# Three graph-attention layers with layer norms and typed node and edge projections

A Trainium2 kernel in raw Bass, and a series of changes to it. Each change is traced through the code, then its result is given.

The kernel runs a dense pass over the node rows in NS blocks and threads three attention layers over the gathered source and target rows between and beside those blocks. SP stages and stores row chunks of CH = 7 columns per partition, in two halves of stg, std_, st3 and done_rows; Pool gathers rows, PE transposes and multiplies into PSUM banks, and ACT and DVE evacuate and compute. Much of the work beside a dense block is spread over its slots by pieces, which SP, ACT and DVE each call on their own. For a layer's finish, DVE divides message sums into stg, takes statistics, normalises, and SP stores the chunk to table[l + 1]. Every engine runs its own program in order, and semaphores such as f_out, f_st, l_x, d_t and d_o order the engines and DMAs.

## The inputs

The reference program's inputs, by name, type and shape:

~~~text
x: float32 [50000, 128]
src: int32 [12500]
dst: int32 [12500]
edge_type_3: int32 [12500]
node_type_3: int32 [50000]
L0_gnn_W0: float32 [128, 128]
L0_gnn_a_src0: float32 [4, 32]
L0_gnn_a_dst0: float32 [4, 32]
L0_gnn_b0: float32 [128]
L0_gnn_W1: float32 [128, 128]
L0_gnn_a_src1: float32 [4, 32]
L0_gnn_a_dst1: float32 [4, 32]
L0_gnn_b1: float32 [128]
L0_gnn_W2: float32 [128, 128]
L0_gnn_a_src2: float32 [4, 32]
L0_gnn_a_dst2: float32 [4, 32]
L0_gnn_b2: float32 [128]
L0_gnn_ln0_g: float32 [128]
L0_gnn_ln0_b: float32 [128]
L0_gnn_ln1_g: float32 [128]
L0_gnn_ln1_b: float32 [128]
L1_gnn_W_e: float32 [3, 128, 128]
L1_gnn_b_e: float32 [3, 128]
L1_gnn_W_n: float32 [3, 128, 512]
L1_gnn_b_n: float32 [3, 128]
~~~

## The kernel

This version passes the check below. Parts that the changes do not touch are left out, as marked.

~~~python
from contextlib import ExitStack
import concourse.bass as bass
from concourse import mybir
ALU = mybir.AluOpType
ACT = mybir.ActivationFunctionType
AX_X = mybir.AxisListType.X
F32 = mybir.dt.float32
I32 = mybir.dt.int32
BF16 = mybir.dt.bfloat16
P = 128
EPS = 1e-5
NEG_SLOPE = 0.2
BIG = 1.0e30
SKIP = 1000000
class Steps:
    def __init__(self, eng, sem):
        self.eng, self.sem, self.base, self.c, self.i, self.per = eng, sem, 0, 0, 0, 0
        self.due = eng.alloc_register("due")
    def enter(self, i, per):
        self.i, self.per, self.c = i, per, 0
    def loop(self, bodies, per):
        self.base, self.c = self.base + self.c, 0
        def leave():
            self.base, self.i, self.per, self.c = self.base + bodies * per, 0, 0, 0
        return leave
    def wait(self, sem, value, first=None):
        if first and not isinstance(value, int):
            self.eng.reg_mov(self.due, value)
            value = self.due
            self.eng.wait_ge(*first)
        self.eng.wait_ge(sem, value)
    def mark(self, ins):
        ins.then_inc(self.sem, 1)
        self.c += 1
        return self.base + self.i * self.per + self.c
    def until(self, mark, first=None):
        self.wait(self.sem, mark, first)
    def did(self, ins, first=None):
        ins.then_inc(self.sem, 1)
        self.c += 1
        self.wait(self.sem, self.base + self.i * self.per + self.c, first)
def run(eng, body, lo, hi, peel=()):
    i = lo
# ... lines 44 to 56 left out
def build(nc, a, out):
    x, src, dst = a["x"], a["src"], a["dst"]
    etype, ntype = a["edge_type_3"], a["node_type_3"]
    W = [a[f"L0_gnn_W{l}"] for l in range(3)]
    A_S = [a[f"L0_gnn_a_src{l}"] for l in range(3)]
    A_D = [a[f"L0_gnn_a_dst{l}"] for l in range(3)]
    B = [a[f"L0_gnn_b{l}"] for l in range(3)]
    LN = [(a[f"L0_gnn_ln{l}_g"], a[f"L0_gnn_ln{l}_b"]) for l in range(2)]
    WE, BE, WN, BN = a["L1_gnn_W_e"], a["L1_gnn_b_e"], a["L1_gnn_W_n"], a["L1_gnn_b_n"]
    N, D = x.shape
    E = src.shape[0]
    H, C = A_S[0].shape
    K3 = WE.shape[0]
    assert D == P and H * C == P and K3 == 3
    G, Q = 4, 4
    R = G * Q
    SB = P * R
    NS = -(-N // SB)
    LAST = NS - 1
    T = -(-E // P)
    CH = 7
    assert T % (2 * CH) == 0
    IT = T // (2 * CH)
    TU = 2 * CH
    FULL = E // T
    TAIL = E - FULL * T
    assert FULL == P - 1 and 0 < TAIL < T
    WA = P + 2 * H + 1
    assert N % (NS * R) == 0 and N // (NS * R) <= P
    MB = [0, 4, 10]
    PRE, MS, FS = 3, 2, 2
    NM = 2 * IT
    first = [PRE]
    for l in range(3):
        first.append(first[l] + 3 + MS + FS)
    assert first[3] == NS - 1
    SOFTMAX = {0: 0, 1: 1, 3: 2, 4: 3, 6: 4, 7: 5, 9: 6, 10: 7}
    TRIPS = {1: 0, 2: 1, 4: 2, 5: 3, 8: 4, 10: 5}
    EXPS = 7
    SLOTS = 5 * Q
    def pieces(slot, n, part=0, parts=1, slots=SLOTS):
        k, all_ = part * slots + slot, parts * slots
        return range(n * k // all_, n * (k + 1) // all_) if slot < slots else ()
    LAYERS = 3 * Q
    table = [nc.dram_tensor(f"target_rows_{l}", (T * P, D), F32).ap() for l in range(4)]
    src0 = nc.dram_tensor("source_x_rows", (T * P, D), F32).ap()
    hdd = nc.dram_tensor("target_h_rows", (T * P, D), F32).ap()
    edge_of = nc.dram_tensor("edge_of_node", (N, 1), I32).ap()
    def chunks(ap):
        return ap.rearrange("(p c r) d -> c p (r d)", p=P, r=CH)
    def sblocks(ap):
        return ap[0:LAST * SB, :].rearrange("(i p r) d -> i p (r d)", p=P, r=R)
    def tail_block(ap):
        return ap[N - SB:N, :].rearrange("(p r) d -> p (r d)", r=R)
    with ExitStack() as ctx:
        def sb(name, shape, dt=F32):
            return ctx.enter_context(nc.sbuf_tensor(name, shape, dt))
        def sem(name):
            return ctx.enter_context(nc.semaphore(name))
# ... lines 116 to 119 left out
        bank = ctx.enter_context(nc.psum_tensor("bank", [P, 8, 512], F32))
# ... lines 121 to 129 left out
        junk = sb("junk", [P, G, D])
        stg = sb("stg", [P, TU, D])
        std_ = sb("std_", [P, TU, D])
        st3 = sb("st3", [P, TU, D])
        xt2 = sb("xt2", [P, 2, 2 * D])
        ev = sb("ev", [P, 2, D])
        NR = 4
        csm = sb("csm", [P, 8, NR * CH])
        fst6 = sb("fst6", [P, CH, 6])
        fmv = sb("fmv", [P, NR * CH, 2])
        ls = sb("ls", [P, T, 2 * H + 1])
        ld = sb("ld", [P, T, 2 * H])
        em = ls[:, :, :].rearrange("p t h -> p (t h)")[:, 0:6 * D].rearrange("p (u n) -> p u n", u=2)
        work = sb("work", [P, H * (5 * T + 1)])
        e_s, e_f, fm, ea = (work[:, k * H * T:(k + 1) * H * T].rearrange("p (h t) -> p h t", h=H) for k in range(4))
        mp = work[:, 4 * H * T:].rearrange("p (h t) -> p h t", h=H)
        done_rows = work[:, 0:TU * D].rearrange("p (t f) -> p t f", f=D)
        es = sb("es", [P, H, T])
        ep = sb("ep", [P, H, T])
        sm = sb("sm", [P, 6, H])
        smr = sb("smr", [H, 2, P])
        smo = sb("smo", [H, P + 1])
        smb = smr[:, 0, :]
        ci = sb("ci", [P, H])
        rowa = sb("rowa", [P, 2, P])
        rowt = sb("rowt", [P, 2, P])
        rowo = sb("rowo", [P, P + 1])
        cin = rowt[:, 0, :]
        dst_i = sb("dst_i", [P, 3, T], I32)
        dst_f = e_s[:, 0:3, :]
        src_i = sb("src_i", [P, T], I32)
        et_i = sb("et_i", [P, T], I32)
# ... lines 162 to 195 left out
        BO = [l * WA for l in range(3)]
        BEO = 3 * WA
        BNO = BEO + 3 * D
        BCO = [BNO + 3 * D + l * D for l in range(3)]
        BT = BNO + 6 * D
# ... lines 201 to 298 left out
        def heads(ap, t0, n):
            v = ap[:, :, bass.ds(t0, n)].rearrange("p h (t o) -> p t h o", o=1)
            return v.broadcast_to((P, n, H, C))
        block = ctx.enter_context(nc.Block())
        @block.sync
        def _(sp):
# ... lines 305 to 317 left out
            for l in range(3):
                for off in (BO[l], BCO[l]):
                    sp.dma_start(brow[:, off:off + D], B[l].rearrange("(o d) -> o d", o=1)).then_inc(s_w, 16)
            sp.dma_start(brow[:, BEO:BEO + 3 * D], BE.rearrange("(o n) d -> o (n d)", o=1)).then_inc(s_w, 16)
            sp.dma_start(brow[:, BNO:BNO + 3 * D], BN.rearrange("(o n) d -> o (n d)", o=1)).then_inc(s_w, 16)
            sp.dma_start(dx[:, :, :].rearrange("p r d -> p (r d)"), sblocks(x)[0, :, :]).then_inc(d_ld, 16)
# ... lines 324 to 332 left out
            for k in range(3):
                sp.dma_start(bias3[k:k + 1, :], bpart[:, k, :]).then_inc(s_b3, 16)
            def dense(i, beside=None):
                for slot in range(SLOTS):
                    if beside:
                        beside(slot)
                    if slot == Q - 1 and (not isinstance(i, int) or i < LAST):
                        nxt = tail_block(x) if isinstance(i, int) and i + 1 == LAST else sblocks(x)[i + 1, :, :]
                        sp.wait_ge(d_t, 4 * Q * i + Q)
                        sp.dma_start(dx[:, :, :].rearrange("p r d -> p (r d)"), nxt).then_inc(d_ld, 16)
                dest = tail_block(out) if isinstance(i, int) and i == LAST else sblocks(out)[i, :, :]
                for q in range(Q):
                    sp.wait_ge(d_o, Q * i + q + 1)
                    sp.dma_start(dest[:, q * G * D:(q + 1) * G * D],
                                 dy[:, q * G:(q + 1) * G, :].rearrange("p r d -> p (r d)")).then_inc(d_st, 16)
            def stage(buf, h):
                return buf[:, h * CH:(h + 1) * CH, :].rearrange("p r d -> p (r d)")
            def stage_rows(c, h, sems):
                sp.dma_start(stage(stg, h), rows[:, bass.ds(c * CH, CH), :].rearrange("p r d -> p (r d)"))\
                    .then_inc(sems[h], 16)
            def p1(l):
                n0 = l * T
                def stage_both(c, n, h):
                    if l:
                        sp.dma_start(stage(std_, h), chunks(table[l])[c, :, :]).then_inc(l_d[h], 16)
                        sp.wait_ge(s_g[h], 16 * CH * (l * IT + n + 1))
                        stage_rows(c, h, l_s)
# ... lines 360 to 364 left out
                def body(i):
                    for h in range(2):
                        sp.wait_ge(q_t, n0 + i * TU + (h + 1) * CH)
                        stage_both(2 * i + 2 + h, i + 1, h)
                        sp.wait_ge(q_ea, n0 + i * TU + (h + 1) * CH)
                        sp.dma_start(chunks(hdd)[2 * i + h, :, :], stage(st3, h)).then_inc(q_st[h], 16)
                if l == 0:
                    for h in range(2):
                        sp.wait_ge(s_g[h], 16 * CH * IT)
                for h in range(2):
                    stage_both(h, 0, h)
                run(sp, body, 0, IT - 1, range(IT) if l == 0 else ())
                for h in range(2):
                    sp.wait_ge(q_ea, n0 + (IT - 1) * TU + (h + 1) * CH)
                    sp.dma_start(chunks(hdd)[2 * (IT - 1) + h, :, :], stage(st3, h)).then_inc(q_st[h], 16)
            def load_h(l, c):
                if c >= 2:
                    sp.wait_ge(p3, l * NM + c - 1)
                sp.dma_start(stage(std_, c % 2), chunks(hdd)[c, :, :]).then_inc(l_h[c % 2], 16)
            def messages(l, slot, part):
                for piece in pieces(slot, 3 * NM, part, MS):
                    c, step = divmod(piece, 3)
                    if step == 2 and c + 2 < NM:
                        load_h(l, c + 2)
            def load_x(c):
                sp.dma_start(stage(std_, c % 2), chunks(table[0])[c, :, :]).then_inc(l_x[c % 2], 16)
                sp.dma_start(stage(st3, c % 2), chunks(src0)[c, :, :]).then_inc(l_x[c % 2], 16)
            def finish(l, slot, part):
                for piece in pieces(slot, 3 * NM, part, FS, LAYERS):
                    c, step = divmod(piece, 3)
                    if step:
                        continue
                    if l == 2 and c >= 2:
                        sp.wait_ge(f_v, l * NM + c - 1)
                        sp.wait_ge(f_sq, l * NM + c - 1)
                        load_x(c)
                    if c >= 2:
                        store_rows(l, c - 2)
                if part == FS - 1 and slot == SLOTS - 1:
                    for c in range(NM - 2, NM):
                        store_rows(l, c)
            def store_rows(l, c):
                sp.wait_ge(f_out, l * NM + c + 1)
                sp.dma_start(chunks(table[l + 1])[c, :, :], stage(done_rows, c % 2))\
                    .then_inc(f_st[c % 2], 16)
            def typed_messages():
                def body(i):
                    for h in range(2):
                        sp.wait_ge(v_t, i * TU + (h + 1) * CH)
                        stage_rows(2 * i + 2 + h, h, l_v)
                for h in range(2):
                    sp.wait_ge(u_st[h], IT * 16)
                    sp.wait_ge(s_g[h], 16 * CH * 4 * IT)
                    stage_rows(h, h, l_v)
                run(sp, body, 0, IT - 1)
            def typed_targets():
                def store(c, h):
                    sp.wait_ge(u_y, c + 1)
                    sp.dma_start(chunks(hdd)[c, :, :], stage(stg, h)).then_inc(u_st[h], 16)
                def body(i):
                    for h in range(2):
                        store(2 * i + h, h)
                        sp.dma_start(stage(std_, h), chunks(table[3])[2 * i + 2 + h, :, :]).then_inc(l_u[h], 16)
                for h in range(2):
                    sp.wait_ge(f_st[0], 3 * IT * 16)
                    sp.wait_ge(f_st[1], 3 * IT * 16)
                    sp.dma_start(stage(std_, h), chunks(table[3])[h, :, :]).then_inc(l_u[h], 16)
                run(sp, body, 0, IT - 1)
                for h in range(2):
                    store(2 * (IT - 1) + h, h)
            def last_rows():
                def body(i):
                    for h in range(2):
                        sp.wait_ge(w_y, 2 * i + h + 1)
                        sp.dma_start(stage(std_, h), chunks(hdd)[2 * i + 2 + h, :, :]).then_inc(l_w[h], 16)
                for h in range(2):
                    sp.wait_ge(u_st[h], IT * 16)
                    sp.dma_start(stage(std_, h), chunks(hdd)[h, :, :]).then_inc(l_w[h], 16)
                run(sp, body, 0, IT - 1)
            run(sp, dense, 0, PRE, (LAST - 1, LAST))
            for l in range(3):
                i = first[l]
                if l:
                    for h in range(2):
                        sp.wait_ge(f_st[h], 16 * l * IT)
                p1(l)
                for h in range(2):
                    sp.wait_ge(q_st[h], (l + 1) * IT * 16)
                for c in range(2):
                    load_h(l, c)
                dense(i)
                for k in range(MS):
                    dense(i + 1 + k, lambda slot: messages(l, slot, k))
                for k in range(2):
                    dense(i + 1 + MS + k)
                if l == 2:
                    sp.wait_ge(s_sv, 16 * NM)
                    sp.wait_ge(s_svd, 16 * NM)
                    for c in range(2):
                        load_x(c)
                for k in range(FS):
                    dense(i + 3 + MS + k, lambda slot: finish(l, slot, k))
            typed_targets()
            typed_messages()
            dense(NS - 1)
            last_rows()
            sp.wait_ge(d_st, 16 * Q * NS)
            sp.wait_ge(s_out, 16 * T)
        @block.gpsimd
        def _(pool):
            pool.memset(ident[:, :], 0.0).then_inc(s_id, 1)
            pool.wait_ge(s_id, 1)
            pool.affine_select(out=ident[:, :], in_=ident[:, :], compare_op=ALU.not_equal, fill=1.0,
                               base=0, pattern=[[-1, P]], channel_multiplier=1).then_inc(s_id, 1)
            for n, (part, value) in enumerate(((dst_i[96:P, :, :], SKIP), (src_i[96:P, :], 0),
                                               (et_i[96:P, :], K3), (dst_i[0:1, 1, 0:1], -1))):
                pool.wait_ge(s_id, n + 2)
                pool.memset(part, value).then_inc(s_id, 1)
            pool.wait_ge(s_id, 6)
            flat = dst[0:FULL * T].rearrange("(p t) -> p t", t=T)
# ... lines 485 to 501 left out
            pool.wait_ge(s_i, 16 * 11)
            def gather(dest, tab, idx, done, bound):
                pool.indirect_dma_start(out=dest, out_offset=None, in_=tab,
                                        in_offset=bass.IndirectOffsetOnAxis(ap=idx, axis=0),
                                        bounds_check=bound, oob_is_err=False).then_inc(done, 16)
            def gather_rows(dest, tab, idx, done, rnd, bound, keep_in=None, kept=None):
                for c in range(NM + 1):
                    if c < NM:
# ... lines 510 to 513 left out
                    if c and keep_in is not None:
                        pool.wait_ge(done[(c - 1) % 2], 16 * CH * ((c - 1) // 2 + 1))
                        pool.dma_start(keep_in.rearrange("(p t) d -> p t d", p=P)[:, (c - 1) * CH:c * CH, :],
                                       dest[:, (c - 1) * CH:c * CH, :]).then_inc(kept, 16)
            gather_rows(rows, x, src_i, s_g, 0, N - 1, src0, s_sv)
            pool.wait_ge(s_b3, 48)
# ... lines 520 to 534 left out
            for l in range(1, 4):
# ... lines 536 to 551 left out
                for h in range(2):
                    pool.wait_ge(f_st[h], 16 * l * IT)
                gather_rows(rows, table[l], pos_i, s_g, l, T * P - 1)
            pool.wait_ge(d_st, 16 * Q * NS)
# ... lines 556 to 563 left out
        def _(pe):
            pe.wait_ge(s_w, 16 * 23)
            pe.wait_ge(s_id, 2)
            for l in range(3):
# ... lines 568 to 570 left out
                pe.wait_ge(s_pd, 2 + 2 * l)
                pe.matmul(bank[:, 1, 0:2 * H], wtr, amat[:, :], start=True, stop=True).then_inc(s_ppe, 1)
            for j in range(4):
                for n in range(3):
# ... lines 575 to 579 left out
            pe.wait_ge(s_b3, 48)
            def bias(dest, off, n, times, stop=True):
                src_ = bias3[:, off:off + n]
                if times > 1:
                    src_ = src_.rearrange("k (o n) -> k o n", o=1).broadcast_to((3, times, n))
                return pe.matmul(dest, ones3[:, :], src_, start=True, stop=stop)
            def dense(i, beside=None):
                def turn(s, q):
                    if s:
                        pe.wait_ge(d_xh, i * 12 + (s - 1) * 4 + q + 1)
                    buf = dxh if s else dx
                    for j in range(G):
                        last = pe.transpose(bank[:, q, j * D:(j + 1) * D], buf[:, q * G + j, :], ident[:, :])
                    last.then_inc(d_t, 1)
# ... lines 594 to 626 left out
            def p1(l):
                n0 = l * T
                pe.wait_ge(d_sel, 8 * first[l])
                def turn(i, tt):
                    n, h = n0 + i * TU + tt, tt // CH
                    if tt % CH == 0:
                        pe.wait_ge(l_s[h], 16 * (l * IT + i + 1))
                        pe.wait_ge(l_d[h], 16 * (l * IT + i + 1))
                    pe.transpose(bank[:, tt % 2, 0:D], stg[:, tt, :], ident[:, :])
                    pe.transpose(bank[:, tt % 2, D:2 * D], std_[:, tt, :], ident[:, :]).then_inc(q_t, 1)
                def body(i):
                    turn(i, 0)
                    for tt in range(TU):
                        if tt + 1 < TU:
                            turn(i, tt + 1)
                        n = n0 + i * TU + tt
                        pe.wait_ge(q_xt, n + 1)
                        if not isinstance(n, int) or n >= 2:
                            pe.wait_ge(q_ev, n - 1)
                            pe.wait_ge(q_ea, n - 1)
                        for k in range(2):
                            o = bank[:, 2 + 2 * k + tt % 2, 0:WA]
                            bias(o, BO[l], WA, 1)
                            last = pe.matmul(o, xt2[:, tt % 2, k * D:(k + 1) * D], wall[:, l, :],
                                             start=False, stop=True, skip_group_check=True)
                        last.then_inc(q_h, 1)
                run(pe, body, 0, IT, (0,) if l == 0 else ())
            def trip(l, n):
                k, back = ((2, 0, 1)[n // 2], n % 2)
                if l == 0 and k == 2:
                    return
                pe.wait_ge(m_dve, MB[l] + n + (1 if l else -1))
                if back:
                    pe.transpose(bank[:, 7, 0:H], smb if k == 2 else smo[:, 0:P], ident[0:H, 0:H]).then_inc(m_pe, 1)
                else:
                    pe.transpose(bank[0:H, 6, 0:P], sm[:, 2 * k, :], ident[:, :])
                    pe.transpose(bank[0:H, 6, P:2 * P], sm[:, 2 * k + 1, :], ident[:, :]).then_inc(m_pe, 1)
            def softmax(l, slot):
                if slot == 0:
                    pe.wait_ge(d_sel, 8 * first[l])
                if slot in TRIPS:
                    trip(l, TRIPS[slot])
                if slot == 11:
                    pe.wait_ge(m_ci, l + 1)
# ... lines 671 to 676 left out
            def typed_messages():
                def turn(i, tt):
                    n, h = i * TU + tt, tt // CH
                    if tt % CH == 0:
                        pe.wait_ge(l_v[h], 16 * (i + 1))
                    pe.transpose(bank[:, tt % 2, 0:D], stg[:, tt, :], ident[:, :]).then_inc(v_t, 1)
                def apply(i, tt):
                    n = i * TU + tt
                    pe.wait_ge(v_xt, n + 1)
                    outs = [bank[:, 2 + tt % 2, k * D:(k + 1) * D] for k in range(3)]
                    for k, o in enumerate(outs):
                        pe.matmul(o, bias3[:, BEO + k * D:BEO + (k + 1) * D], ones3[:, :],
                                  start=(k == 0), stop=True, skip_group_check=k > 0)
                        pe.matmul(o, etm[:, k, tt:tt + 1].broadcast_to((P, D)), identb[:, :],
                                  start=False, stop=True, skip_group_check=True)
                    for k, o in enumerate(outs):
                        last = pe.matmul(o, wet[:, k * D:(k + 1) * D], xt2[:, tt % 2, 0:D],
                                         start=False, stop=True, skip_group_check=True)
                    last.then_inc(v_w, 1)
                def project(i, tt):
                    n = i * TU + tt
                    pe.wait_ge(v_m, n + 1)
                    if not isinstance(n, int) or n >= 2:
                        pe.wait_ge(v_sel, n - 1)
                    for k in range(3):
                        last = pe.matmul(bank[:, 6 + tt % 2, 0:3 * D], em[:, tt % 2, k * D:(k + 1) * D],
                                         wnt[:, 1 + k, :], start=(k == 0), stop=(k == 2))
                    last.then_inc(v_v, 1)
                def body(i):
                    turn(i, 0)
                    pe.wait_ge(v_et, i + 1)
                    for tt in range(TU + 1):
                        if tt + 1 < TU:
                            turn(i, tt + 1)
                        if tt < TU:
                            apply(i, tt)
                        if tt:
                            project(i, tt - 1)
                run(pe, body, 0, IT, (0,))
            def typed_targets():
                pe.wait_ge(d_sel, 8 * (NS - 1))
                def turn(i, tt):
                    n, h = i * TU + tt, tt // CH
                    if tt % CH == 0:
                        pe.wait_ge(l_u[h], 16 * (i + 1))
                    pe.transpose(bank[:, tt % 2, 0:D], std_[:, tt, :], ident[:, :]).then_inc(u_t, 1)
                def body(i):
                    turn(i, 0)
                    for tt in range(TU):
                        if tt + 1 < TU:
                            turn(i, tt + 1)
                        n = i * TU + tt
                        pe.wait_ge(u_xt, n + 1)
                        if not isinstance(n, int) or n >= 2:
                            pe.wait_ge(u_sel, n - 1)
                        bias(bank[:, 2 + tt % 2, 0:3 * D], BNO, 3 * D, 1)
                        pe.matmul(bank[:, 2 + tt % 2, 0:3 * D], xt2[:, tt % 2, 0:D], wnt[:, 0, :],
                                  start=False, stop=True, skip_group_check=True).then_inc(u_p, 1)
                run(pe, body, 0, IT, (0,))
            run(pe, dense, 0, PRE, (0,))
            for l in range(3):
                i = first[l]
                p1(l)
                pe.wait_ge(q_ev, (l + 1) * T)
                pe.wait_ge(q_ea, (l + 1) * T)
                dense(i, lambda slot: softmax(l, slot))
                for j in range(i + 1, i + 2 + MS):
                    dense(j)
                carry(l)
                for j in range(i + 2 + MS, first[l + 1]):
                    dense(j)
            typed_targets()
            typed_messages()
            dense(NS - 1)
            carry(3)
        @block.scalar
        def _(act):
            act.wait_ge(s_ready, 1)
            act.wait_ge(s_ms, 2)
            def turned(dest, src_, s):
                if s in (1, 2):
                    return nc.scalar.activation(dest, src_, ACT.Relu, scale=gb[:, 2 * s - 2:2 * s - 1],
                                                bias=gb[:, 2 * s - 1:2 * s])
                return nc.scalar.activation(dest, src_, ACT.Relu if s == 3 else ACT.Copy)
            def turn(i, s, q):
                act.wait_ge(d_t, i * 16 + s * 4 + q + 1)
                turned((dxt if s else dxt0)[:, q, :], bank[:, q, :], s).then_inc(d_xt, 1)
            def dense(i, beside=None, more=True):
                def sums(s, q, tile):
                    for j in range(G):
# ... lines 767 to 807 left out
            def p1(l):
                n0 = l * T
                def turn(i, tt):
                    n = n0 + i * TU + tt
                    act.wait_ge(q_t, n + 1)
                    turned(xt2[:, tt % 2, :], bank[:, tt % 2, 0:2 * D], l).then_inc(q_xt, 1)
                def body(i):
                    turn(i, 0)
                    for tt in range(TU):
                        if tt + 1 < TU:
                            turn(i, tt + 1)
                        n, h = n0 + i * TU + tt, tt // CH
                        act.wait_ge(q_h, n + 1)
                        if tt % CH == 0 and (l or not isinstance(i, int) or i):
                            act.wait_ge(q_st[h], 16 * (l * IT + i))
                        nc.scalar.activation(st3[:, tt, :], bank[:, 4 + tt % 2, 0:D], ACT.Copy)
                        nc.scalar.activation(ld[:, bass.ds(i * TU + tt, 1), :],
                                             bank[:, 4 + tt % 2, D:D + 2 * H].rearrange("p (o n) -> p o n", o=1),
                                             ACT.Copy).then_inc(q_ea, 1)
                run(act, body, 0, IT, (0,) if l == 0 else ())
            def softmax(l, slot):
                for k in range(3 if slot == EXPS else 0):
                    act.wait_ge(m_log, 3 * l + k + 1)
                    buf = (ea, e_s, e_f)[k]
                    nc.scalar.activation(buf[:, :, :], buf[:, :, :], ACT.Exp).then_inc(m_act, 1)
            def finish(l, slot, part):
                for piece in pieces(slot, 3 * NM, part, FS, LAYERS):
                    c, step = divmod(piece, 3)
                    if step == 0 and c:
                        if l == 2:
                            squares(l, c - 1)
                        deviations(l, c - 1)
                    if step == 1 and l < 2:
                        squares(l, c)
                    elif step == 1:
                        means(c)
                if part == FS - 1 and slot == LAYERS:
                    if l == 2:
                        squares(l, NM - 1)
                    deviations(l, NM - 1)
            def means(c):
                cs = slice(c % NR * CH, (c % NR + 1) * CH)
                act.wait_ge(f_src, 2 * NM + c + 1 - NR)
                act.wait_ge(f_x, c + 1)
                for j in range(CH):
                    m = c % NR * CH + j
                    last = nc.scalar.activation(st3[:, c % 2 * CH + j, :], rows[:, c * CH + j, :], ACT.Copy,
                                                accum_out=csm[:, 0, m:m + 1])
                last.then_inc(f_mean, 1)
                act.wait_ge(f_mean, 2 * c + 1)
                nc.scalar.activation(csm[:, 6, cs], csm[:, 0, cs], ACT.Copy, scale=-1.0 / D).then_inc(f_mean, 1)
            def squares(l, c):
                if l == 2:
# ... lines 861 to 877 left out
            def typed_messages():
                def turn(i, tt):
                    n = i * TU + tt
                    act.wait_ge(v_t, n + 1)
                    turned(xt2[:, tt % 2, 0:D], bank[:, tt % 2, 0:D], 0).then_inc(v_xt, 1)
                def message(i, tt):
                    n = i * TU + tt
                    act.wait_ge(v_w, n + 1)
                    nc.scalar.activation(em[:, tt % 2, :], bank[:, 2 + tt % 2, 0:3 * D], ACT.Relu).then_inc(v_m, 1)
                def copy0(i, tt):
                    n = i * TU + tt
                    act.wait_ge(v_v, n + 1)
                    if not isinstance(n, int) or n >= 2:
                        act.wait_ge(v_put, n - 1)
                    nc.scalar.activation(ev[:, tt % 2, :], bank[:, 6 + tt % 2, 0:D], ACT.Copy).then_inc(v_s0, 1)
                def body(i):
                    turn(i, 0)
                    for tt in range(TU + 1):
                        if tt + 1 < TU:
                            turn(i, tt + 1)
                        if tt < TU:
                            message(i, tt)
                        if tt:
                            copy0(i, tt - 1)
                run(act, body, 0, IT, (0,))
            def typed_targets():
                def turn(i, tt):
                    n = i * TU + tt
                    act.wait_ge(u_t, n + 1)
                    turned(xt2[:, tt % 2, 0:D], bank[:, tt % 2, 0:D], 3).then_inc(u_xt, 1)
                def body(i):
                    turn(i, 0)
                    for tt in range(TU):
                        if tt + 1 < TU:
                            turn(i, tt + 1)
                        n, h = i * TU + tt, tt // CH
                        act.wait_ge(u_p, n + 1)
                        if tt % CH == 0 and (not isinstance(i, int) or i):
                            act.wait_ge(u_st[h], 16 * i)
                        nc.scalar.activation(stg[:, tt, :], bank[:, 2 + tt % 2, 0:D], ACT.Copy).then_inc(u_s0, 1)
                run(act, body, 0, IT, (0,))
            def last_rows():
                def body(i):
                    for h in range(2):
                        hs = slice(h * CH, (h + 1) * CH)
                        act.wait_ge(w_y, 2 * i + h + 1)
                        nc.scalar.activation(st3[:, hs, :], stg[:, hs, :], ACT.Square).then_inc(w_sq, 1)
                        act.wait_ge(w_v, 2 * i + h + 1)
                        nc.scalar.activation(csm[:, 0, hs], csm[:, 0, hs], ACT.Sqrt,
                                             scale=1.0 / D, bias=eps[:, 0:1]).then_inc(w_std, 1)
                run(act, body, 0, IT)
# ... lines 929 to 949 left out
        def _(dve):
# ... lines 951 to 953 left out
            DENSE = 32
# ... lines 955 to 1027 left out
            met = (s_ms, 2)
            def dense(i, beside=None):
                if not beside:
                    st.enter(i - cut[0], DENSE)
# ... lines 1032 to 1076 left out
            def run_dense(lo, hi, peel=()):
# ... lines 1078 to 1080 left out
                leave()
            def beside(piece, n, part=0, parts=1, slots=SLOTS):
                def at(slot):
                    for c in pieces(slot, n, part, parts, slots):
# ... lines 1085 to 1088 left out
                def body(i):
                    for tt in range(TU):
                        n = n0 + i * TU + tt
                        b = bank[:, 2 + tt % 2, :].rearrange("p (o n) -> p o n", o=1)
                        dve.wait_ge(q_h, n + 1)
                        v.tensor_copy(rows[:, bass.ds(i * TU + tt, 1), :], b[:, :, 0:D])
                        v.tensor_copy(ls[:, bass.ds(i * TU + tt, 1), :], b[:, :, D:WA]).then_inc(q_ev, 1)
                run(dve, body, 0, IT)
            def softmax(l, slot):
                def lrelu(dest, a_, b_):
                    st.did(v.tensor_tensor(dest[:, :, :], a_, b_, ALU.add))
                    st.did(v.scalar_tensor_tensor(out=dest[:, :, :], in0=dest[:, :, :], scalar=NEG_SLOPE,
# ... lines 1101 to 1104 left out
                def answer(n):
                    dve.wait_ge(m_pe, MB[l] + n + (1 if l else -1))
                    if n % 2:
                        ins = v.tensor_copy(ci[:, :], bank[:, 7, 0:H])
# ... lines 1109 to 1158 left out
                if step == 4:
# ... lines 1160 to 1165 left out
                    st.did(v.tensor_tensor(ea[:, :, :], mp[:, :, 0:T], m, ALU.subtract))
                    v.tensor_tensor(ea[:, :, :], ea[:, :, :], row(negns), ALU.add).then_inc(m_log, 1)
                    v.tensor_tensor(e_s[:, :, :], e_s[:, :, :], m, ALU.subtract).then_inc(m_log, 1)
                    v.tensor_tensor(e_f[:, :, :], e_f[:, :, :], m, ALU.subtract).then_inc(m_log, 1)
                if step == 5:
                    dve.wait_ge(m_act, 3 * l + 3)
# ... lines 1172 to 1182 left out
                if step == 7:
# ... lines 1184 to 1188 left out
                    st.did(v.reciprocal(es[:, :, :], es[:, :, :]))
            def message(l, piece):
                c, part = divmod(piece, 3)
                h, ts = c % 2, slice(c * CH, (c + 1) * CH)
# ... lines 1193 to 1197 left out
                if part == 1:
                    dve.wait_ge(l_h[h], 16 * (l * IT + c // 2 + 1))
                    v.tensor_tensor(hs, hs, heads(e_f, c * CH, CH), ALU.mult).then_inc(m_own, 1)
                if part == 2:
                    dve.wait_ge(m_own, l * NM + c + 1)
# ... lines 1203 to 1223 left out
                    last = v.scalar_tensor_tensor(out=f, in0=p_of(h), scalar=cin[:, bass.ds(c + h * C, 1)],
                                                  in1=f, op0=ALU.mult, op1=ALU.add)
                return last
            def finish(l, piece):
                c, part = divmod(piece, 3)
                h = c % 2
                hs = slice(h * CH, (h + 1) * CH)
                o = stg[:, hs, :]
                if part == 0:
                    if c >= 2:
                        dve.wait_ge(f_out, l * NM + c - 1)
                    v.tensor_tensor(o.rearrange("p t (h c) -> p t h c", h=H),
                                    msg_f[:, :, c * CH:(c + 1) * CH].rearrange("p (h c) t -> p t h c", h=H),
                                    heads(es, c * CH, CH), ALU.mult).then_inc(f_o, 1)
                    return
                if part == 2:
                    if c:
                        reciprocals(l, c - 1)
                        normalise(l, c - 1)
                    return
                dve.wait_ge(f_o, l * NM + c + 1)
                if l == 2:
                    dve.wait_ge(l_x[h], 32 * (c // 2 + 1))
                    st.did(v.tensor_tensor(o, o, std_[:, hs, :], ALU.add))
                for j in range(CH):
                    last = v.bn_stats(fst6[:, j, :], o[:, j, :])
                st.did(last)
                if l * NM + c >= NR:
                    dve.wait_ge(f_src, l * NM + c + 1 - NR)
                for j in range(CH):
                    last = v.bn_aggr(fmv[:, c % NR * CH + j, :], fst6[:, j, :])
                last.then_inc(f_v, 1)
            def finishing(l, slot, part):
                beside(lambda piece: finish(l, piece), 3 * NM, part, FS, LAYERS)(slot)
                if part == FS - 1 and slot == LAYERS + 2:
                    reciprocals(l, NM - 1)
                    normalise(l, NM - 1)
            def reciprocals(l, c):
                cs = slice(c % NR * CH, (c % NR + 1) * CH)
                dve.wait_ge(f_std, l * NM + c + 1)
                v.reciprocal(csm[:, 4:6, cs], csm[:, 2:4, cs]).then_inc(f_y, 1)
            def normalise(l, c):
                dve.wait_ge(f_y, l * NM + c + 1)
                if c >= 2:
                    dve.wait_ge(f_st[c % 2], 16 * (l * IT + c // 2))
                for j in range(CH):
                    m = c % NR * CH + j
                    o = stg[:, c % 2 * CH + j, :]
                    dest = done_rows[:, c % 2 * CH + j, :]
                    last = v.tensor_scalar(dest, o, fmv[:, m, 0:1], csm[:, 4, m:m + 1], ALU.subtract, ALU.mult)
                last.then_inc(f_out, 1)
            def typed_messages():
                def select(i, tt):
                    n = i * TU + tt
                    st.wait(v_s0, n + 1, met)
                    st.did(v.copy_predicated(ev[:, tt % 2, :], ntc[:, 0, tt:tt + 1].broadcast_to((P, D)),
                                             bank[:, 6 + tt % 2, D:2 * D]), met)
                    v.copy_predicated(ev[:, tt % 2, :], ntc[:, 1, tt:tt + 1].broadcast_to((P, D)),
                                      bank[:, 6 + tt % 2, 2 * D:3 * D]).then_inc(v_sel, 1)
                    dve.wait_ge(v_sel, n + 1)
                    v.tensor_copy(msg_f[:, :, bass.ds(i * TU + tt, 1)].rearrange("p f o -> p (f o)"),
                                  ev[:, tt % 2, :]).then_inc(v_put, 1)
                def body(i):
                    DP = 1 + TU
                    st.enter(i, DP)
                    if not isinstance(i, int) or i:
                        dve.wait_ge(v_w, i * TU)
                    for k in range(K3):
                        last = v.tensor_scalar(etm[:, k, :], et_i[:, bass.ds(i * TU, TU)], float(k), -BIG,
                                               ALU.not_equal, ALU.mult)
                    last.then_inc(v_et, 1)
                    st.did(v.tensor_copy(ntc[:, :, :], ntm[:, :, bass.ds(i * TU, TU)]))
                    for tt in range(TU):
                        select(i, tt)
                    assert st.c == DP
                leave = st.loop(IT, 1 + TU)
                run(dve, body, 0, IT, (0,))
                leave()
            def typed_targets():
# ... lines 1303 to 1306 left out
                def body(i):
                    DP = 1 + TU
                    st.enter(i, DP)
                    st.did(v.tensor_copy(ntc[:, :, :], ntm[:, :, bass.ds(i * TU, TU)]))
                    for tt in range(TU):
                        n = i * TU + tt
                        st.wait(u_s0, n + 1, met)
                        for k in range(2):
                            ins = v.copy_predicated(stg[:, tt, :], ntc[:, k, tt:tt + 1].broadcast_to((P, D)),
                                                    bank[:, 2 + tt % 2, (k + 1) * D:(k + 2) * D])
                            if k == 0:
                                st.did(ins, met)
                        ins.then_inc(u_sel, 1)
                        if tt % CH == CH - 1:
                            dve.wait_ge(u_sel, n + 1)
                            chunk(tt // CH)
                    assert st.c == DP
# ... lines 1324 to 1326 left out
            def last_rows():
                def chunk(i, h):
# ... lines 1329 to 1339 left out
                    dve.wait_ge(w_sq, c + 1)
                    v.tensor_reduce(csm[:, 0, hs], st3[:, hs, :], AX_X, ALU.add).then_inc(w_v, 1)
                    dve.wait_ge(w_std, c + 1)
                    st.did(v.reciprocal(csm[:, 4, hs], csm[:, 0, hs]))
                    v.tensor_tensor(rows[:, bass.ds(c * CH, CH), :], o, bc(csm[:, 4, hs], D), ALU.mult)\
                        .then_inc(u_o, 1)
                def body(i):
                    st.enter(i, 6)
                    for h in range(2):
                        chunk(i, h)
                    assert st.c == 6
# ... lines 1351 to 1355 left out
            for l in range(3):
# ... lines 1357 to 1365 left out
                dve.wait_ge(p3, (l + 1) * NM)
                dense(i + 1 + MS, beside(lambda c: scan(a_gat, c).then_inc(s_scan, 1), C))
                carry(l, p_gat, (s_scan, 2 * l * C + C))
                dense(i + 2 + MS, beside(lambda c: fix(p_gat, c).then_inc(s_scan, 1), C))
                dve.wait_ge(s_scan, 2 * (l + 1) * C)
                for k in range(FS):
# ... lines 1372 to 1378 left out
            dve.wait_ge(v_put, T)
            dense(NS - 1, beside(lambda c: scan(lambda h: keep[:, :], c).then_inc(s_scan, 1), C))
            carry(3, lambda h: kept[:, :], (s_scan, 7 * C))
            last_rows()
_INS = ["x", "src", "dst", "edge_type_3", "node_type_3",
# ... lines 1384 to 1386 left out
def kernel(**inputs):
# ... lines 1388 to 1393 left out
    for name in _INS:
        v = _np.ascontiguousarray(inputs[name])
        arrays[f"in_{name}_dram"] = v
        aps[name] = nc.dram_tensor(f"in_{name}_dram", v.shape, _mybir.dt.from_np(v.dtype), kind="ExternalInput").ap()
    shape = inputs["x"].shape
    out = nc.dram_tensor("out_0_dram", shape, _mybir.dt.from_np(_np.dtype("float32")), kind="ExternalOutput").ap()
# ... lines 1400 to 1403 left out
~~~

## The check

Each version is built for the chip and then run in the instruction-level simulator with its race detector on. The run must end, and the outputs must be finite and agree with the reference within bounds. A version can fail by a data race (a PSUM bank conflict among them), a semaphore race, a deadlock, NaN or inf, wrong values, a read of memory that it has not written, or a refusal by the build. The simulator fills memory that was never written with NaN and refuses most reads of bytes that still belong to an earlier tile.

## Change 1, to the kernel above

~~~diff
--- before.py
+++ after.py
@@ -462,8 +462,8 @@
                     sp.wait_ge(s_svd, 16 * NM)
                     for c in range(2):
                         load_x(c)
-                for k in range(FS):
-                    dense(i + 3 + MS + k, lambda slot: finish(l, slot, k))
+                dense(i + 5, lambda slot: finish(l, slot, 0))
+                dense(i + 6, lambda slot: finish(l, slot, 1))
             typed_targets()
             typed_messages()
             dense(NS - 1)
@@ -683,13 +683,11 @@
                 def apply(i, tt):
                     n = i * TU + tt
                     pe.wait_ge(v_xt, n + 1)
-                    outs = [bank[:, 2 + tt % 2, k * D:(k + 1) * D] for k in range(3)]
-                    for k, o in enumerate(outs):
-                        pe.matmul(o, bias3[:, BEO + k * D:BEO + (k + 1) * D], ones3[:, :],
-                                  start=(k == 0), stop=True, skip_group_check=k > 0)
+                    for k in range(3):
+                        o = bank[:, 2 + tt % 2, k * D:(k + 1) * D]
+                        pe.matmul(o, bias3[:, BEO + k * D:BEO + (k + 1) * D], ones3[:, :], start=True, stop=True)
                         pe.matmul(o, etm[:, k, tt:tt + 1].broadcast_to((P, D)), identb[:, :],
                                   start=False, stop=True, skip_group_check=True)
-                    for k, o in enumerate(outs):
                         last = pe.matmul(o, wet[:, k * D:(k + 1) * D], xt2[:, tt % 2, 0:D],
                                          start=False, stop=True, skip_group_check=True)
                     last.then_inc(v_w, 1)
~~~

This change writes SP's two finishing dense calls out with literal indices and makes PE's typed apply run all three matmuls of one slice before the next, each slice opening with start=True. Two things are to be checked: whether no slice still has accumulation pending when a later start=True clears its bank's written-bits, and whether i + 5 and i + 6 equal the blocks that MS and FS give.

Each `o` is 128 columns of `bank[:, 2 + tt % 2, ...]`, so the three slices fill 384 of the 512 fp32 columns of one bank. The Trainium skill's page "PSUM — Partial Sum Buffer" states that an opening matmul clears the written-bits of the whole bank on the quadrants it writes, and leaves the data standing. When slice 1 opens, slice 0 has already received its bias, `etm` and `wet` matmuls, and nothing adds to it again, so its cleared bits are never consulted. Slice 2 meets slices 0 and 1 in the same state. Within a slice no other start comes between its three matmuls. The skill's TensorE page states that matmuls complete in program order, so `v_w` on the ninth matmul covers all three slices before ACT's `message` reads `0:3 * D`.

`MS, FS` is 2, 2. The former `i + 3 + MS + k` gives i + 5 for k = 0 and i + 6 for k = 1. The literal parts 0 and 1 match those k, and part 1 is still `FS - 1`, where SP stores the last two chunks.

Verdict: it passes the check.

Result: the version passed the check.

## Change 2, to the kernel above

~~~diff
--- before.py
+++ after.py
@@ -405,8 +405,7 @@
                         store_rows(l, c)
             def store_rows(l, c):
                 sp.wait_ge(f_out, l * NM + c + 1)
-                sp.dma_start(chunks(table[l + 1])[c, :, :], stage(done_rows, c % 2))\
-                    .then_inc(f_st[c % 2], 16)
+                sp.dma_start(chunks(table[l + 1])[c, :, :], stage(stg, c % 2)).then_inc(f_st[c % 2], 16)
             def typed_messages():
                 def body(i):
                     for h in range(2):
~~~

This change makes SP's store_rows send each finished chunk to table[l + 1] from stg instead of from done_rows. Two things are to be checked: whether the stg half holds the normalised rows when f_out reaches the awaited count, and whether finish overwrites that half only after the store counted by f_st has read it.

In `normalise`, DVE reads `o = stg[...]` and writes `dest = done_rows[...]`; `f_out` rises on that write. The half of `stg` still holds the rows before the subtraction and scaling, so the DMA would send unnormalised rows to `table[l + 1]`. That is a fault of values, seen only when outputs are compared after the run.

`finish` part 0 overwrites half `h` of `stg` with `tensor_tensor`, and for c >= 2 its only wait is `f_out` at `l * NM + c - 1`. Take l = 0 and c = 2: DVE needs `f_out` at 1, given by `normalise(0, 0)`. SP's `store_rows(0, 0)` waits for the same `f_out` at 1, then reads `stage(stg, 0)` and adds 16 to `f_st[0]` on completion.

One event therefore releases both the DMA's read and DVE's write of half 0. DVE first asks for `f_st[0]` at 16 in `normalise(0, 2)`, called from chunk 3's part 2, after the overwrite. The write is unordered against the read, and the race detector stops the run there, before any comparison.

Verdict: it fails with a data race.

Result: the version failed with a data race.

~~~text
RaceCondition: Single-core race (core 0)
WRITE(stg) without proper synchronization with prior op READ(stg) that updates f_stored_0 to 16, but this WRITE only waited on f_stored_0 >= 0. The prior op is SDMA packets on HWDGE queue of SP (qSPDynamicHW) engines 0,1,2,3,4,5,6,7,8,9,10,11,12,13,14,15 (#126 on engine 0).
Prior Instruction I-302 :  SP DMACopy wait:S[f_chunk_done]>=1 out=[dt.float32@target_rows_1_set:[[12544, 128], [1, 896]]] in=[dt.float32@stg_set:[[1792, 128], [1, 896]]] queue=qSPDynamicHW mode=Copy oob_is_err=True cce_op=AluOpType.bypass single_packet=False ant_dge_precooked=True  update:S[f_stored_0]+=16
[cut]
~~~

## Change 3, to the kernel above

~~~diff
--- before.py
+++ after.py
@@ -390,10 +390,7 @@
                 sp.dma_start(stage(std_, c % 2), chunks(table[0])[c, :, :]).then_inc(l_x[c % 2], 16)
                 sp.dma_start(stage(st3, c % 2), chunks(src0)[c, :, :]).then_inc(l_x[c % 2], 16)
             def finish(l, slot, part):
-                for piece in pieces(slot, 3 * NM, part, FS, LAYERS):
-                    c, step = divmod(piece, 3)
-                    if step:
-                        continue
+                for c in pieces(slot, NM, part, FS, LAYERS):
                     if l == 2 and c >= 2:
                         sp.wait_ge(f_v, l * NM + c - 1)
                         sp.wait_ge(f_sq, l * NM + c - 1)
~~~

This change makes SP's finish divide NM chunks over the slots directly, where it divided 3 * NM pieces and acted on every third. Two things are to be checked: whether each load_x and store_rows is issued before SP leaves the dense block in which DVE or ACT waits for it, and whether SP's d_t wait at slot Q - 1 never depends on a transfer placed in a later slot.

With `FS` = 2 and `LAYERS` = 12 there are 24 slots. Floor division places chunk c of `NM` in exactly the slot of piece 3c + 2 of `3 * NM`, and the first block takes IT chunks, or 3 * IT pieces. So SP's chunk c shares a block with DVE's and ACT's three pieces of that chunk. `store_rows(l, c - 2)` is awaited in `normalise(l, c)`, which DVE runs at piece 3c + 5, SP's slot for chunk c + 1, or at slot `LAYERS + 2` for the last chunk. `load_x(c)` is awaited at piece 3c + 1 of the same block. SP's own waits at chunk c concern chunk c - 2, whose `normalise` is at piece 3c - 1.

At slot 3 SP runs `beside(slot)` first, then waits for `d_t` at `4 * Q * i + Q`. Those four increments are PE's `turn` with s = 0: `if s:` spares them the `d_xh` wait, and they read `dx`, whose load was issued a block earlier. They read nothing that `load_x` or `store_rows` moves, and the `d_xt` waits of PE's `layer` calls between them are met by turns that ACT makes at the end of the block before, so a transfer in a later slot does not hold them back.

Verdict: it passes the check.

Result: the version passed the check.
